# A change to a kernel

A Trainium2 kernel in Tile for eight cores. Each change is traced through the code before it is run; then its result is given, and at the end why.

## The inputs

From the reference program:

~~~python
kernel_name = 'mk_prb_d2_jaxref_r4_b24995'
~~~

The reference program's inputs, by name, type and shape, before any split over the cores:

~~~text
L0_attn_x: bfloat16 [8, 1024, 256]
L0_attn_A: bfloat16 [256, 16, 16]
L0_attn_Bm: bfloat16 [256, 16]
L0_attn_Cm: bfloat16 [256, 16]
L0_attn_Dm: bfloat16 [256]
L0_attn_ln_w: bfloat16 [256]
L0_attn_ln_b: bfloat16 [256]
L0_attn_W_out: bfloat16 [256, 256]
L0_attn_b_out: bfloat16 [256]
L0_ffn_router_weight: bfloat16 [8, 256]
L0_ffn_correction_bias: bfloat16 [8]
L0_ffn_w_gate: bfloat16 [8, 256, 128]
L0_ffn_w_up: bfloat16 [8, 256, 128]
L0_ffn_w_down: bfloat16 [8, 128, 256]
L0_ffn_sw_gate: bfloat16 [256, 128]
L0_ffn_sw_up: bfloat16 [256, 128]
L0_ffn_sw_down: bfloat16 [128, 256]
L1_attn_w_qkv: bfloat16 [768, 256]
L1_attn_w_o: bfloat16 [256, 256]
L1_ffn_wg: bfloat16 [256, 8]
L1_ffn_w1: bfloat16 [8, 256, 1024]
L1_ffn_b1: bfloat16 [8, 1024]
L1_ffn_w2: bfloat16 [8, 1024, 256]
L1_ffn_b2: bfloat16 [8, 256]
~~~

## The kernel

This version passes the check below.

~~~python
import numpy as np
import ml_dtypes
import concourse.bass as bass
from concourse import mybir
from concourse.libnrt import PhysicalAddress
from concourse.replica_groups import get_dma_mask_from_physical, logical_to_physical_core_id
from concourse.kernels.custom_comms.mesh import tile_mesh_allgather_device, tile_mesh_alltoall_device
F32 = mybir.dt.float32
F16 = mybir.dt.float16
BF = mybir.dt.bfloat16
I32 = mybir.dt.int32
OP = mybir.AluOpType
AF = mybir.ActivationFunctionType
AX = mybir.AxisListType
CORES = ("core_a", "core_b", "hbm")
ALL = [list(range(8))]
CAP = 192
HC = CAP // 2
ROUNDS = -(-(512 - CAP) // CAP)
EXTRA = ROUNDS * CAP
def input_shard_spec():
    return {
        "L0_attn_x": (CORES, None, None),
        "L0_attn_A": (CORES, None, None),
        "L0_attn_Bm": (CORES, None),
        "L0_attn_Cm": (CORES, None),
        "L0_attn_Dm": (CORES,),
    }
def kernel(tc, ins, outs):
    nc = tc.nc
    out = outs[0]
    sb = tc.tile_pool(name="sb", bufs=1)
    wk = tc.tile_pool(name="wk", bufs=2)
    ps = tc.tile_pool(name="ps", bufs=2, space=bass.MemoryType.PSUM)
    dr = tc.tile_pool(name="dr", bufs=1, space=bass.MemoryType.DRAM)
    with sb as sb, wk as wk, ps as ps, dr as dr:
        body(tc, nc, ins, out, sb, wk, ps, dr)
def body(tc, nc, ins, out, sb, wk, ps, dr):
    V, S, G, T = nc.vector, nc.scalar, nc.gpsimd, nc.tensor
    dma = nc.sync.dma_start
    def PS(tag, dt=F32, n=512):
        return ps.tile([128, n], dt, tag=tag, name="p_" + tag, bufs={"mm": 4, "tr": 2, "ac": 2}[tag])
    def small(shape, nm, dt=F32):
        return sb.tile(shape, dt, name=nm)
    def step(g, n=1):
        for _ in range(n):
            if next(g, "end") == "end":
                return False
        return True
    def run(g):
        for _ in g:
            pass
    man = tc.manual_schedule()
    man.__enter__()
    x_sb = sb.tile([128, 8, 256], BF, name="x_sb", tag="x_sb")
    xv = ins["L0_attn_x"][0].rearrange("(t p) d -> p t d", p=128)
    Ah = sb.tile([128, 4, 16], BF, name="Ah")
    dma(out=Ah[:], in_=ins["L0_attn_A"].rearrange("(g d) n m -> (d n) g m", g=4))
    ch16 = np.zeros((128, 128 + 8 + 128), np.float16)
    ch16[:, 0:128] = np.eye(128)
    ch16[:, 128:136] = (np.arange(128)[:, None] // 16 == np.arange(8)[None, :])
    ch16[:, 136:264] = np.triu(np.ones((128, 128)))
    chs = sb.tile([128, 264], F16, name="chs")
    S.dma_start(out=chs[:], in_=nc.inline_tensor(ch16, name="cst_h")[:, :])
    dma(out=x_sb[:, 0:4], in_=xv[:, 0:4])
    idh = chs[:, 0:128]
    mask8 = chs[:, 128:136]
    triu = chs[:, 136:264]
    idb = sb.tile([128, 128], BF, name="idb")
    dma(out=idb[:], in_=nc.inline_tensor(np.eye(128).astype(ml_dtypes.bfloat16), name="cst_b")[:, :])
    bc = sb.tile([8, 128], BF, name="bc")
    dma(out=bc[0:4, :], in_=ins["L0_attn_Bm"].rearrange("(g d) n -> g (d n)", g=4))
    dma(out=bc[4:8, :], in_=ins["L0_attn_Cm"].rearrange("(g d) n -> g (d n)", g=4))
    dma(out=x_sb[:, 4:8], in_=xv[:, 4:8])
    rw_n = sb.tile([8, 256], BF, name="rw_n")
    dma(out=rw_n[:], in_=ins["L0_ffn_router_weight"][:, :])
    cst = np.zeros((128, 8 + 8 + 8 + 8 + 8), np.float32)
    cst[:, 0:8] = 8 - np.arange(8)[None, :]
    cst[:, 8:16] = np.arange(8)[None, :] * CAP - 1
    cst[:, 16:24] = (np.arange(128)[:, None] // 16 == np.arange(8)[None, :])
    cst[:, 24:32] = np.arange(8)[None, :] * (EXTRA - CAP) + 7 * CAP
    cst[:, 32:40] = np.arange(8)[None, :] * EXTRA - CAP
    cf = sb.tile([128, 40], F32, name="cf")
    dma(out=cf[:], in_=nc.inline_tensor(cst, name="cst_f")[:, :])
    rev8 = cf[:, 0:8]
    ebase = cf[:, 8:16]
    mask8f = cf[:, 16:24]
    eover = cf[:, 24:32]
    ekey = cf[:, 32:40]
    cb_b = sb.tile([128, 8], BF, name="cb_b")
    dma(out=cb_b[:], in_=ins["L0_ffn_correction_bias"][:].unsqueeze(0).to_broadcast([128, 8]))
    Dh = sb.tile([1, 32], BF, name="Dh")
    dma(out=Dh[:], in_=ins["L0_attn_Dm"][:].unsqueeze(0))
    e127 = sb.tile([1, 128], F16, name="e127")
    dma(out=e127[:], in_=nc.inline_tensor((np.arange(128) == 127).astype(np.float16)[None, :], name="cst_e")[:, :])
    wg_sb = sb.tile([128, 9, 2, 128], BF, name="wg_sb", tag="wg")
    wu_sb = sb.tile([128, 9, 2, 128], BF, name="wu_sb", tag="wu")
    wd_sb = sb.tile([128, 9, 256], BF, name="wd_sb")
    dma(out=wg_sb[:, 8], in_=ins["L0_ffn_sw_gate"].rearrange("(p k) i -> p k i", p=128))
    dma(out=wu_sb[:, 8], in_=ins["L0_ffn_sw_up"].rearrange("(p k) i -> p k i", p=128))
    dma(out=wg_sb[:, 0:8], in_=ins["L0_ffn_w_gate"].rearrange("e (p k) i -> p e k i", p=128))
    dma(out=wu_sb[:, 0:8], in_=ins["L0_ffn_w_up"].rearrange("e (p k) i -> p e k i", p=128))
    dma(out=wd_sb[:, 0:8, :], in_=ins["L0_ffn_w_down"].rearrange("e i h -> i e h"))
    dma(out=wd_sb[:, 8, :], in_=ins["L0_ffn_sw_down"][:, :])
    wo_n = sb.tile([128, 2, 256], BF, name="wo_n")
    dma(out=wo_n[:], in_=ins["L0_attn_W_out"].rearrange("(k p) i -> p k i", p=128))
    lnb_n = sb.tile([4, 128], BF, name="lnb_n")
    dma(out=lnb_n[0:2, :], in_=ins["L0_attn_ln_w"].rearrange("(k p) -> k p", p=128))
    dma(out=lnb_n[2:4, :], in_=ins["L0_attn_ln_b"].rearrange("(k p) -> k p", p=128))
    bo = sb.tile([1, 256], BF, name="bo")
    dma(out=bo[:], in_=ins["L0_attn_b_out"][:].unsqueeze(0))
    wgt = sb.tile([128, 2, 8], BF, name="wgt")
    dma(out=wgt[:], in_=ins["L1_ffn_wg"].rearrange("(k p) e -> p k e", p=128))
    wv_n = sb.tile([128, 2, 256], BF, name="wv_n")
    dma(out=wv_n[:], in_=ins["L1_attn_w_qkv"][512:768, :].rearrange("(k p) d -> p k d", p=128))
    wo1_n = sb.tile([128, 2, 256], BF, name="wo1_n")
    dma(out=wo1_n[:], in_=ins["L1_attn_w_o"].rearrange("(k p) f -> p k f", p=128))
    b12_n = sb.tile([80, 128], BF, name="b12_n")
    dma(out=b12_n[0:64, :], in_=ins["L1_ffn_b1"].rearrange("e (k p) -> (e k) p", p=128))
    dma(out=b12_n[64:80, :], in_=ins["L1_ffn_b2"].rearrange("e (k p) -> (e k) p", p=128))
    iota = sb.tile([128, CAP], F16, name="iota")
    dma(out=iota[:], in_=nc.inline_tensor(np.tile(np.arange(CAP, dtype=np.float16), (128, 1)), name="cst_i")[:, :])
    pid = nc.sync.partition_id()
    lt = np.zeros((8, 128, 8), np.float32)
    for r in range(8):
        lt[r, :, :r] = 1.0
    ltm = small([128, 8], "ltm")
    dma(out=ltm[:], in_=nc.inline_tensor(lt, name="cst_lt")[bass.ds(pid, 1), :, :].rearrange("a p r -> (a p) r"))
    mhalf = sb.tile([128, 8], F32, name="mhalf")
    G.memset(mhalf[:], -0.5)
    warm = small([128, 1], "warm")
    S.activation(warm[:], mhalf[:, 0:1], AF.Silu)
    Vt = sb.tile([128, 4, 8, 128], F16, name="Vt", tag="Vt")
    V.memset(Vt[:, 0], 0.0)
    G.memset(Vt[:, 1:4], 0.0)
    def rstd(mv, rs, nm, n):
        ve = small([128, n], "ve" + nm)
        V.tensor_scalar(ve[:], mv[:, :, 1], 1e-5, None, OP.add)
        G.tensor_tensor(rs[:], ve[:], mhalf[:, 0:n], OP.pow)
    def stats(src, tiles, st, mv):
        for t in tiles:
            V.bn_stats(st[:, t, :], src(t))
            V.bn_aggr(mv[:, t, :], st[:, t, :])
    st0, mv0, rs0 = small([128, 8, 6], "st0"), small([128, 8, 2], "mv0"), small([128, 8], "rs0")
    nb0 = small([128, 8], "nb0")
    rs0p = small([128, 8], "rs0p")
    LA = wk.tile([128, 4, 128], F16, name="LA", tag="LA")
    LT = wk.tile([128, 4, 128], F16, name="LT", tag="LT")
    for q in range(2):
        V.tensor_tensor(LA[:, 2 * q:2 * q + 2].rearrange("p g (a m) -> p g a m", a=8), Ah[:, 2 * q:2 * q + 2].unsqueeze(2).to_broadcast([128, 2, 8, 16]),
                        mask8.unsqueeze(1).unsqueeze(3).to_broadcast([128, 2, 8, 16]), OP.mult)
    def stat0(t):
        V.bn_stats(st0[:, t, :], x_sb[:, t, :])
        V.bn_aggr(mv0[:, t, :], st0[:, t, :])
    def pow0(h):
        ve = small([128, 4], f"ve0{h}")
        V.tensor_scalar(ve[:], mv0[:, 4 * h:4 * h + 4, 1], 1e-5, None, OP.add)
        G.tensor_tensor(rs0[:, 4 * h:4 * h + 4], ve[:], mhalf[:, 0:4], OP.pow)
    stat0(0)
    stat0(1)
    onesb = sb.tile([128, 128], BF, name="onesb")
    G.memset(onesb[:], 1.0)
    zk = sb.tile([128, 32], BF, name="zk")
    G.memset(zk[:], 0.0)
    kd = dr.tile([256, 32], BF, name="kd")
    dma(out=kd[128:256, :], in_=zk[:])
    ones_h = sb.tile([128, 128], F16, name="ones_h")
    G.memset(ones_h[:], 1.0)
    Vk = sb.tile([128, 4, 128], F16, name="Vk")
    Wk = sb.tile([128, 4, 128], F16, name="Wk")
    bct = small([128, 8], "bct")
    Cbd = sb.tile([128, 4, 8], F16, name="Cbd")
    xTr = sb.tile([128, 2, 1024], BF, name="xTr", tag="xTr")
    rwT = sb.tile([128, 2, 8], BF, name="rwT")
    def raw_T(t):
        pt = PS("tr", BF, 1024)
        for j in range(2):
            for k in range(2):
                T.transpose(pt[:, (2 * k + j) * 128:(2 * k + j + 1) * 128], x_sb[:, t + j, k::2], idb[:])
        S.activation(xTr[:, :, t * 128:(t + 2) * 128], pt[:, 0:512].rearrange("p (k q) -> p k q", k=2), AF.Copy)
    for q in range(2):
        pt = PS("tr", F16, 1024)
        for g in range(2):
            T.transpose(pt[:, g * 128:(g + 1) * 128], LA[:, 2 * q + g, :], idh)
        S.activation(LT[:, 2 * q:2 * q + 2].rearrange("p g m -> p (g m)"), pt[:, 0:256], AF.Copy)
    pt = PS("tr", BF, 1024)
    T.transpose(pt[:, 0:8], bc[:], idb[0:8, 0:8])
    V.tensor_copy(bct[:], pt[:, 0:8])
    V.tensor_copy(Vk[:, :, 127], bct[:, 0:4])
    V.tensor_copy(Wk[:, :, 0], bct[:, 4:8])
    V.tensor_tensor(Cbd[:], mask8f.unsqueeze(1).to_broadcast([128, 4, 8]), bct[:, 4:8].unsqueeze(2).to_broadcast([128, 4, 8]), OP.mult)
    stat0(2)
    pw = {"LA": LA, "LT": LT}
    def kstep(p):
        LA, LT = pw["LA"], pw["LT"]
        nLA = wk.tile([128, 4, 128], F16, name="LA", tag="LA")
        nLT = wk.tile([128, 4, 128], F16, name="LT", tag="LT")
        for q in range(2):
            pa = PS("mm")
            for i in range(2):
                g = 2 * q + i
                if p < 64:
                    T.matmul(pa[:, i * 128:(i + 1) * 128], LT[:, g], LA[:, g], start=True, stop=True, skip_group_check=True)
                T.matmul(pa[:, 256 + i * 128:384 + i * 128], LA[:, g], LT[:, g], start=True, stop=True, skip_group_check=True)
            if p < 64:
                V.tensor_copy(nLA[:, 2 * q:2 * q + 2].rearrange("p g m -> p (g m)"), pa[:, 0:256])
            S.activation(nLT[:, 2 * q:2 * q + 2].rearrange("p g m -> p (g m)"), pa[:, 256:512], AF.Copy)
        pv = PS("ac")
        for g in range(4):
            T.matmul(pv[:, g * p:(g + 1) * p], LT[:, g], Vk[:, g, 128 - p:128], start=True, stop=True, skip_group_check=True)
        for g in range(4):
            T.matmul(pv[:, 256 + g * p:256 + (g + 1) * p], LA[:, g], Wk[:, g, 0:p], start=True, stop=True, skip_group_check=True)
        V.tensor_copy(Vk[:, :, 128 - 2 * p:128 - p], pv[:, 0:4 * p].rearrange("p (g m) -> p g m", g=4))
        S.activation(Wk[:, :, p:2 * p], pv[:, 256:256 + 4 * p].rearrange("p (g m) -> p g m", g=4), AF.Copy)
        pw["LA64"] = LA
        pw["LA"], pw["LT"] = nLA, nLT
    xs = sb.tile([128, 8, 8, 32], F16, name="xs", tag="xs")
    xh = sb.tile([128, 8, 256], F16, name="xh", tag="xh")
    def mk_xs(t):
        V.tensor_scalar(xs[:, :, t, :], x_sb[:, t, :].rearrange("p (s d) -> p s d", s=8), mv0[:, t, 0:1], rs0[:, t:t + 1], OP.subtract, OP.mult)
    def mk_xh(t):
        G.tensor_copy(xh[:, t, :].rearrange("p (s d) -> p s d", s=8), xs[:, :, t, :])
    xT = sb.tile([128, 2, 1024], F16, name="xT")
    def mk_xT(t):
        pt = PS("tr", F16, 1024)
        for j in range(2):
            for k in range(2):
                T.transpose(pt[:, (2 * k + j) * 128:(2 * k + j + 1) * 128], xh[:, t + j, k::2], idh)
        S.activation(xT[:, :, t * 128:(t + 2) * 128], pt[:, 0:512].rearrange("p (k q) -> p k q", k=2), AF.Copy)
    kstep(1)
    stat0(3)
    pow0(0)
    kstep(2)
    stat0(4)
    stat0(5)
    kstep(4)
    stat0(6)
    stat0(7)
    pow0(1)
    kstep(8)
    for t in range(4):
        mk_xs(t)
        mk_xh(t)
    kstep(16)
    for t in range(4, 8):
        mk_xs(t)
    xr = sb.tile([128, 8, 8, 32], F16, name="xr", tag="xr")
    tile_mesh_alltoall_device(tc, xr[:].rearrange("p r t d -> p r (t d)"), xs[:].rearrange("p r t d -> p r (t d)"), replica_groups=ALL)
    for t in range(4, 8):
        mk_xh(t)
    kstep(32)
    mk_xT(0)
    def top2(cur_, nt, nm, o0, o1, vals):
        for r_, s in enumerate((o0, o1)):
            m = small([128, nt], f"m{nm}{r_}")
            V.tensor_reduce(m[:], cur_, AX.X, OP.max)
            yield
            eq = small([128, nt, 8], f"eq{nm}{r_}")
            V.tensor_tensor(eq[:], cur_, m[:].unsqueeze(2).to_broadcast([128, nt, 8]), OP.is_ge)
            yield
            V.tensor_tensor(eq[:], eq[:], rev8.unsqueeze(1).to_broadcast([128, nt, 8]), OP.mult)
            yield
            f = small([128, nt], f"f{nm}{r_}")
            V.tensor_reduce(f[:], eq[:], AX.X, OP.max)
            yield
            V.tensor_tensor(s, eq[:], f[:].unsqueeze(2).to_broadcast([128, nt, 8]), OP.is_equal)
            yield
            vals.append(m)
            if r_ == 0:
                nxt = small([128, nt, 8], f"n{nm}")
                V.scalar_tensor_tensor(nxt[:], s, -1e30, cur_, OP.mult, OP.add)
                cur_ = nxt[:]
                yield
    cB, combs = [], []
    def router0():
        plg = PS("ac")
        for t in range(8):
            for k in range(2):
                T.matmul(plg[:, t * 8:(t + 1) * 8], xTr[:, k, t * 128:(t + 1) * 128], rwT[:, k, :], start=(k == 0), stop=(k == 1), skip_group_check=True)
        for k in range(2):
            T.matmul(plg[:, 64:72], onesb[:], rwT[:, k, :], start=(k == 0), stop=(k == 1), skip_group_check=True)
        rws = small([128, 8], "rws")
        V.tensor_copy(rws[:], plg[:, 64:72])
        yield
        lgm = small([128, 8, 8], "lgm")
        V.tensor_tensor(lgm[:], rws[:].unsqueeze(1).to_broadcast([128, 8, 8]), mv0[:, :, 0:1].to_broadcast([128, 8, 8]), OP.mult)
        yield
        V.tensor_tensor(lgm[:], plg[:, 0:64].rearrange("p (t e) -> p t e", t=8), lgm[:], OP.subtract)
        yield
        V.tensor_tensor(lgm[:], lgm[:], rs0[:].unsqueeze(2).to_broadcast([128, 8, 8]), OP.mult)
        yield
        sc = sb.tile([128, 8, 8], F32, name="sc")
        S.activation(sc[:], lgm[:], AF.Tanh, scale=0.5)
        V.tensor_scalar(sc[:], sc[:], 0.5, 0.5, OP.mult, OP.add)
        cbf = sb.tile([128, 8], F32, name="cbf")
        V.tensor_copy(cbf[:], cb_b[:])
        V.scalar_tensor_tensor(nb0[:], mv0[:, :, 0], -1.0, rs0[:], OP.mult, OP.mult)
        V.tensor_scalar(rs0p[:], rs0[:], 1.0, None, OP.add)
        yield
        ch = small([128, 8, 8], "ch")
        V.tensor_tensor(ch[:], sc[:], cbf[:].unsqueeze(1).to_broadcast([128, 8, 8]), OP.add)
        yield
        c4 = ch[:].rearrange("p t (g q r) -> p (t g) q r", g=2, q=2)
        pmx = small([128, 16, 2], "pmx")
        V.tensor_tensor(pmx[:], c4[:, :, :, 0], c4[:, :, :, 1], OP.max)
        psm = small([128, 16, 2], "psm")
        V.tensor_tensor(psm[:], c4[:, :, :, 0], c4[:, :, :, 1], OP.add)
        yield
        gs = small([128, 16], "gs")
        V.tensor_tensor(gs[:], pmx[:, :, 0], pmx[:, :, 1], OP.add)
        yield
        V.tensor_tensor(gs[:], gs[:], psm[:, :, 0], OP.max)
        yield
        V.tensor_tensor(gs[:], gs[:], psm[:, :, 1], OP.max)
        yield
        gs2 = gs[:].rearrange("p (t g) -> p t g", g=2)
        gm = small([128, 8, 2], "gm")
        V.tensor_tensor(gm[:, :, 0], gs2[:, :, 0], gs2[:, :, 1], OP.is_ge)
        V.tensor_tensor(gm[:, :, 1], gs2[:, :, 0], gs2[:, :, 1], OP.is_lt)
        yield
        mk = small([128, 8, 8], "mk")
        V.tensor_tensor(mk[:].rearrange("p t (g q) -> p t g q", g=2), ch[:].rearrange("p t (g q) -> p t g q", g=2),
                        gm[:].unsqueeze(3).to_broadcast([128, 8, 2, 4]), OP.mult)
        yield
        s0 = small([128, 8, 8], "s0A")
        s1 = small([128, 8, 8], "s1A")
        yield from top2(mk[:], 8, "A", s0[:], s1[:], [])
        sel = small([128, 8, 8], "sel")
        V.tensor_tensor(sel[:], s0[:], s1[:], OP.add)
        yield
        V.tensor_tensor(sel[:], sel[:], sc[:], OP.mult)
        yield
        den = small([128, 8], "den")
        V.tensor_reduce(den[:], sel[:], AX.X, OP.add)
        yield
        V.tensor_scalar(den[:], den[:], 1e-20, None, OP.add)
        yield
        V.reciprocal(den[:], den[:])
        yield
        comb = sb.tile([128, 8, 8], F16, name="comb")
        V.tensor_tensor(comb[:].rearrange("p e t -> p t e"), sel[:], den[:].unsqueeze(2).to_broadcast([128, 8, 8]), OP.mult)
        yield
        combs.append(comb)
    act = sb.tile([128, 9, 1024], F16, name="act", tag="act")
    def ffn0(h):
        hs = slice(h * 512, (h + 1) * 512)
        for e in (8, 0, 1, 2, 3, 4, 5, 6, 7):
            pg = PS("mm")
            pu = PS("mm")
            for k in range(2):
                T.matmul(pg[:], wg_sb[:, e, k, :], xT[:, k, hs], start=(k == 0), stop=(k == 1))
            sg = wk.tile([128, 512], F16, name="sg", tag="sg")
            S.activation(sg[:], pg[:], AF.Silu)
            yield
            for k in range(2):
                T.matmul(pu[:], wu_sb[:, e, k, :], xT[:, k, hs], start=(k == 0), stop=(k == 1))
            V.tensor_tensor(act[:, e, hs], sg[:], pu[:], OP.mult)
            yield
    def actmul(h, e):
        hs = slice(h * 512, (h + 1) * 512)
        (G if e % 2 else V).tensor_tensor(act[:, e, hs], act[:, e, hs], cB[h][0][:, e, :], OP.mult)
    r0 = router0()
    f0 = ffn0(0)
    f1 = ffn0(1)
    kstep(64)
    L128 = pw["LT"]
    pk = PS("ac")
    for g in range(4):
        T.matmul(pk[:, g * 8:(g + 1) * 8], Vk[:, g, :], Cbd[:, g, :], start=(g == 0), stop=False, skip_group_check=True)
    T.matmul(pk[:, 0:32], e127[:], Dh[:], start=False, stop=True, skip_group_check=True)
    kr = sb.tile([128, 32], BF, name="kr")
    V.tensor_copy(kr[:], pk[:, 0:32])
    dma(out=kd[0:128, :], in_=kr[:])
    Tp = sb.tile([128, 128, 32], BF, name="Tp", tag="Tp")
    kd_ap = kd[:, :]
    dma(out=Tp[:], in_=bass.AP(kd_ap.tensor, kd_ap.offset, [[32, 128], [32, 128], [1, 32]]))
    for q in range(2):
        pt = PS("tr", F16, 1024)
        for i in range(2):
            T.transpose(pt[:, i * 128:(i + 1) * 128], Vk[:, 2 * q + i, :], idh)
        for i in range(2):
            diag = bass.AP(Vt[:].tensor, Vt[:, 2 * q + i, 0, 0:1].offset, [list(Vt[:].ap[0]), [144, 8], [1, 16]])
            S.activation(diag, pt[:, i * 128:(i + 1) * 128].rearrange("p (a b) -> p a b", a=8), AF.Copy)
    Wt = sb.tile([128, 4, 128], F16, name="Wt")
    V.tensor_copy(Wt[:, :, 1:128], Wk[:, :, 127:0:-1])
    pwl = PS("tr")
    for g in range(4):
        T.matmul(pwl[:, g:g + 1], pw["LA64"][:, g], Wk[:, g, 64:65], start=True, stop=True, skip_group_check=True)
    V.tensor_copy(Wt[:, :, 0], pwl[:, 0:4])
    Wbd = sb.tile([128, 8, 4, 128], F16, name="Wbd", tag="Wbd")
    def mk_Wbd(c, act_=False):
        if act_:
            S.activation(Wbd[:, c].rearrange("p g t -> p (g t)"), Wt[:].rearrange("p g t -> p (g t)"), AF.Copy, scale=mask8f[:, c:c + 1])
        else:
            V.tensor_scalar(Wbd[:, c], Wt[:], mask8f[:, c:c + 1], None, OP.mult)
    raw_T(0)
    for c in range(4):
        mk_Wbd(c)
    raw_T(2)
    Ssb = sb.tile([128, 4, 8, 8], F32, name="Ssb")
    pS = PS("ac")
    for g in range(4):
        for d in range(8):
            T.matmul(pS[:, g * 64:(g + 1) * 64], Vt[:, g, d, :], xr[:, :, :, g * 8 + d], start=(d == 0), stop=(d == 7), skip_group_check=True)
    V.tensor_copy(Ssb[:].rearrange("p g b c -> p (g b c)"), pS[:, 0:256])
    H = sb.tile([128, 4, 8, 8], F16, name="H")
    G.memset(H[:, :, :, 0:1], 0.0)
    V.tensor_copy(H[:, :, :, 1], Ssb[:, :, :, 0])
    pr = PS("tr", BF, 1024)
    for k in range(2):
        T.transpose(pr[:, k * 8:k * 8 + 8], rw_n[:, k::2], idb[0:8, 0:8])
    for c in range(1, 7):
        ph = PS("ac")
        for g in range(4):
            T.matmul(ph[:, g * 8:(g + 1) * 8], L128[:, g], H[:, g, :, c], start=True, stop=True, skip_group_check=True)
        V.tensor_tensor(H[:, :, :, c + 1], ph[:, 0:32].rearrange("p (g b) -> p g b", g=4), Ssb[:, :, :, c], OP.add)
        if c == 1:
            V.tensor_copy(rwT[:].rearrange("p k e -> p (k e)"), pr[:, 0:16])
        if c < 3:
            raw_T(2 * c + 2)
            mk_Wbd(c + 3)
        elif c < 5:
            mk_xT(2 * c - 4)
            mk_Wbd(c + 3)
        else:
            step(r0, 3)
            step(f0, 1)
    woT = sb.tile([128, 2, 256], BF, name="woT")
    wo1T = sb.tile([128, 2, 256], BF, name="wo1T")
    PT = sb.tile([128, 2, 256], F32, name="PT")
    lnf = small([128, 4], "lnf")
    b1T = small([128, 80], "b1T")
    boh = sb.tile([1, 256], F16, name="boh")
    ys = sb.tile([128, 8, 8, 32], F16, name="ys", tag="ys")
    for g in range(4):
        py = PS("mm")
        for d in range(8):
            T.matmul(py[:, d * 64:(d + 1) * 64], Tp[:, :, g * 8 + d], xr[:, :, :, g * 8 + d], start=(d == 0), stop=False, skip_group_check=True)
        for d in range(8):
            T.matmul(py[:, d * 64:(d + 1) * 64], Wbd[:, d, g, :], H[:, g].rearrange("p b c -> p (b c)"), start=False, stop=(d == 7), skip_group_check=True)
        o_ = ys[:, :, :, g * 8:(g + 1) * 8].rearrange("p b c d -> p (b c) d")
        i_ = py[:, :].rearrange("p (d q) -> p q d", d=8)
        if g == 3:
            V.tensor_copy(o_, i_)
        else:
            S.activation(o_, i_, AF.Copy)
        step(r0, 2)
    yr = sb.tile([128, 8, 8, 32], F16, name="yr", tag="yr")
    tile_mesh_alltoall_device(tc, yr[:].rearrange("p r t d -> p r (t d)"), ys[:].rearrange("p r t d -> p r (t d)"), replica_groups=ALL)
    mk_xT(6)
    for _ in range(6):
        step(f0, 1)
        step(r0, 3)
    run(r0)
    step(f0, 1)
    pt = PS("tr", F16, 1024)
    T.transpose(pt[0:64, 0:128], combs[0][:].rearrange("p e t -> p (e t)"), idh)
    cT = sb.tile([64, 128], F16, name="cT")
    V.tensor_copy(cT[:], pt[0:64, 0:128])
    cd = dr.tile([64, 128], F16, name="cd")
    dma(out=cd[:, :], in_=cT[:])
    cdv = cd[:, :].rearrange("(e t) q -> e (t q)", e=8).unsqueeze(0)
    for h in range(2):
        cB.append((sb.tile([128, 8, 512], F16, name=f"cB{h}", tag="cB" if h == 0 else "Vt"), cdv[:, :, h * 512:(h + 1) * 512].to_broadcast([128, 8, 512])))
    for h in range(2):
        dma(out=cB[h][0][:], in_=cB[h][1])
    w1_sb, w2_sb = [], []
    tags = ["ys"] + [None] * 7 + ["xs", "xr", "xTr", "xh", None, None, "yr", "cB"]
    for e in range(8):
        a = sb.tile([128, 2, 1024], BF, name=f"w1_{e}", tag=tags[2 * e] or f"w1_{e}")
        b = sb.tile([128, 8, 256], BF, name=f"w2_{e}", tag=tags[2 * e + 1] or f"w2_{e}")
        w1_sb.append(a)
        w2_sb.append(b)
    def load_experts(es):
        for e in es:
            dma(out=w1_sb[e][:], in_=ins["L1_ffn_w1"][e].rearrange("(k p) h -> p k h", p=128))
            dma(out=w2_sb[e][:], in_=ins["L1_ffn_w2"][e].rearrange("(k p) m -> p k m", p=128))
    load_experts(range(4))
    xd = [dr.tile([8 * CAP, 256], F16, name=f"xd{h}") for h in range(2)]
    zx = sb.tile([128, 256], F16, name="zx")
    V.memset(zx[:], 0.0)
    for h in range(2):
        dma(out=xd[h][:, :].rearrange("(q p) d -> p q d", p=128), in_=zx[:].unsqueeze(1).to_broadcast([128, 8 * CAP // 128, 256]))
    x1 = sb.tile([128, 8, 256], F32, name="x1")
    st2, mv2, rs2 = small([128, 8, 6], "st2"), small([128, 8, 2], "mv2"), [small([128, 4], f"rs2{h}") for h in range(2)]
    yg = sb.tile([128, 8, 2, 128], F16, name="yg", tag="Wbd")
    def ln2(h):
        for t in range(4 * h, 4 * h + 4):
            V.bn_stats(st2[:, t, :], yr[:, :, t, :])
            V.bn_aggr(mv2[:, t, :], st2[:, t, :])
            yield
        rstd(mv2[:, 4 * h:4 * h + 4], rs2[h], f"2{h}", 4)
    yns = {}
    def mk_yn(t):
        yn = wk.tile([128, 256], F16, name="yn", tag="yn", bufs=4)
        V.tensor_scalar(yn[:].rearrange("p (r d) -> p r d", r=8), yr[:, :, t, :], mv2[:, t, 0:1], rs2[t // 4][:, t % 4:t % 4 + 1], OP.subtract, OP.mult)
        yns[t] = yn
    def gelu(t):
        pt = PS("tr", F16, 1024)
        for k in range(2):
            T.transpose(pt[:, k * 128:(k + 1) * 128], yns[t][:, k * 128:(k + 1) * 128], idh)
        for k in range(2):
            S.activation(yg[:, t, k, :], pt[:, k * 128:(k + 1) * 128][:, ::-1], AF.Gelu, bias=lnf[:, 2 + k:3 + k], scale=lnf[:, k:k + 1])
    st1 = [small([128, 4, 6], f"st1{h}") for h in range(2)]
    mv1 = [small([128, 4, 2], f"mv1{h}") for h in range(2)]
    rs1 = [small([128, 4], f"rs1{h}") for h in range(2)]
    accs, xxs = {}, {}
    def mk_xx(t):
        xxs[t] = wk.tile([128, 256], F32, name="xx", tag="xx", bufs=4)
        S.activation(xxs[t][:], x_sb[:, t, :], AF.Identity, bias=nb0[:, t:t + 1], scale=rs0p[:, t:t + 1])
    def down_a(t):
        ts_ = slice(t * 128, (t + 1) * 128)
        accs[t] = acc = PS("ac" if t < 2 else "mm")[:, 0:256]
        T.matmul(acc, ones_h[0:1, 0:128], boh[:], start=True, stop=False)
        for e in (8, 0, 2, 4, 6, 1, 3, 5, 7):
            T.matmul(acc, act[:, e, ts_], wd_sb[:, e, :], start=False, stop=False)
    def down_b(t):
        acc = accs[t]
        for k in range(2):
            T.matmul(acc, yg[:, t, k, :], woT[:, k, :], start=False, stop=(k == 1))
        V.tensor_tensor(x1[:, t, :], acc, xxs[t][:], OP.add)
        V.bn_stats(st1[t // 4][:, t % 4, :], x1[:, t, :])
        V.bn_aggr(mv1[t // 4][:, t % 4, :], st1[t // 4][:, t % 4, :])
    xh1 = [sb.tile([128, 4, 256], F16, name=f"xh1{h}", tag="Tp" if h == 0 else "xh11") for h in range(2)]
    ss = [sb.tile([128, 4, 16], F16, name=f"ss{h}") for h in range(2)]
    cum = [small([128, 4, 16], f"cum{h}") for h in range(2)]
    xsum = [small([128, 2, 4], f"xsum{h}") for h in range(2)]
    sl = [small([128, 4, 8], f"sl{h}") for h in range(2)]
    sv = [small([128, 4, 8], f"sv{h}") for h in range(2)]
    cnt = [small([128, 16], f"cnt{h}") for h in range(2)]
    lv = [[], []]
    def route(h):
        rstd(mv1[h], rs1[h], f"1{h}", 4)
        yield
        xl1s = []
        for j in range(4):
            t = 4 * h + j
            xn1 = wk.tile([128, 256], F32, name="xn1", tag="xn1")
            V.tensor_scalar(xn1[:], x1[:, t, :], mv1[h][:, j, 0:1], rs1[h][:, j:j + 1], OP.subtract, OP.mult)
            S.activation(xh1[h][:, j, :], xn1[:], AF.Copy)
            xl1 = wk.tile([128, 256], F16, name="xl1", tag="xl1", bufs=4)
            G.tensor_tensor(xl1[:], xn1[:], xh1[h][:, j, :], OP.subtract)
            xl1s.append(xl1)
            yield
        plg1 = PS("ac")
        for j in range(4):
            pt = PS("tr", F16, 1024)
            for k in range(2):
                T.transpose(pt[:, k * 128:(k + 1) * 128], xh1[h][:, j, k * 128:(k + 1) * 128], idh)
            for k in range(2):
                T.transpose(pt[:, 256 + k * 128:256 + (k + 1) * 128], xl1s[j][:, k * 128:(k + 1) * 128], idh)
            xt1 = wk.tile([128, 512], F16, name="xt1", tag="xt1")
            if j % 2:
                V.tensor_copy(xt1[:], pt[:, 0:512])
            else:
                S.activation(xt1[:], pt[:, 0:512], AF.Copy)
            yield
            for i in range(4):
                T.matmul(plg1[:, j * 8:(j + 1) * 8], xt1[:, i * 128:(i + 1) * 128], wgt[:, i % 2, :], start=(i == 0), stop=(i == 3), skip_group_check=True)
            yield
        lg1 = small([128, 4, 8], f"lg1{h}")
        V.tensor_copy(lg1[:].rearrange("p t e -> p (t e)"), plg1[:, 0:32])
        yield
        yield from top2(lg1[:], 4, f"B{h}", ss[h][:, :, 0:8], ss[h][:, :, 8:16], lv[h])
        pcu = PS("ac")
        for j in range(4):
            T.matmul(pcu[:, j * 16:j * 16 + 16], triu, ss[h][:, j, :], start=True, stop=(j == 0), skip_group_check=True)
            for j2 in range(j):
                T.matmul(pcu[:, j * 16:j * 16 + 16], ones_h[:], ss[h][:, j2, :], start=False, stop=(j2 == j - 1), skip_group_check=True)
        V.tensor_copy(cum[h][:].rearrange("p t e -> p (t e)"), pcu[:, 0:64])
        for j in range(4):
            T.matmul(pcu[:, 64:80], ones_h[:], ss[h][:, j, :], start=(j == 0), stop=(j == 3), skip_group_check=True)
        for j in range(4):
            for k in range(2):
                T.matmul(pcu[:, 80 + k * 4 + j:81 + k * 4 + j], xh1[h][:, j, k * 128:(k + 1) * 128], ones_h[:, 0:1], start=True, stop=True, skip_group_check=True)
        se = small([128, 4, 8], f"se{h}")
        V.tensor_tensor(se[:], ss[h][:, :, 0:8], ss[h][:, :, 8:16], OP.add)
        V.tensor_tensor(sl[h][:], cum[h][:, :, 0:8], cum[h][:, :, 8:16], OP.add)
        V.tensor_tensor(se[:], se[:], sl[h][:], OP.mult)
        V.tensor_scalar(sv[h][:], se[:], -1.0, None, OP.add)
        V.tensor_copy(cnt[h][:], pcu[:, 64:80])
        V.tensor_copy(xsum[h][:], pcu[:, 80:88].rearrange("p (k t) -> p k t", k=2))
        yield
    def prep(src, dst, i):
        pt = PS("tr", BF, 1024)
        for o in range(2):
            T.transpose(pt[:, o * 128:(o + 1) * 128], src[:, o, i * 128:(i + 1) * 128], idb[:])
        S.activation(dst[:, i, :], pt[:, 0:256], AF.Copy)
    l0_ = ln2(0)
    for j in range(4):
        step(l0_, 1)
        step(f0, 1)
        prep((wo_n, wo1_n)[j // 2], (woT, wo1T)[j // 2], j % 2)
    run(l0_)
    pt = PS("tr", BF, 1024)
    T.transpose(pt[:, 0:4], lnb_n[:], idb[0:4, 0:4])
    V.tensor_copy(lnf[:], pt[:, 0:4])
    V.tensor_copy(boh[:], bo[:])
    step(f0, 1)
    for t in range(2):
        mk_yn(t)
    step(f0, 1)
    for t in range(2, 4):
        mk_yn(t)
    l1_ = ln2(1)
    for j in range(4):
        step(l1_, 1)
        step(f0, 1)
    run(l1_)
    run(f0)
    step(f1, 6)
    for t in range(4):
        mk_xx(t)
    for e in range(8):
        actmul(0, e)
    man.__exit__(None, None, None)
    gelu(0)
    gelu(1)
    down_a(0)
    gelu(2)
    down_a(1)
    gelu(3)
    for t in range(4, 8):
        mk_yn(t)
    down_a(2)
    gelu(4)
    down_a(3)
    gelu(5)
    for t in range(4):
        down_b(t)
    gelu(6)
    gelu(7)
    ra = route(0)
    run(ra)
    run(f1)
    for e in (1, 0, 3, 2, 5, 4, 7, 6):
        actmul(1, e)
    for t in range(4, 8):
        mk_xx(t)
    load_experts(range(4, 8))
    pb = PS("tr", BF, 1024)
    T.transpose(pb[:, 0:80], b12_n[:], idb[0:80, 0:80])
    V.tensor_copy(b1T[:], pb[:, 0:80])
    for t in range(4, 8):
        down_a(t)
        down_b(t)
    for k in range(2):
        pp = PS("mm")
        for f in range(2):
            T.matmul(pp[:, 0:256], wv_n[:, f, k * 128:(k + 1) * 128], wo1T[:, f, :], start=(f == 0), stop=(f == 1))
        V.tensor_copy(PT[:, k, :], pp[:, 0:256])
    gidx = [sb.tile([128, 4, 2], I32, name=f"gidx{h}") for h in range(2)]
    g0 = [small([128, 4], f"g0{h}") for h in range(2)]
    first = [small([128, 4], f"first{h}") for h in range(2)]
    gearly = [sb.tile([128, 4], I32, name=f"gearly{h}") for h in range(2)]
    def gates(h):
        gd = small([128, 4], f"gd{h}")
        V.tensor_tensor(gd[:], lv[h][0][:], lv[h][1][:], OP.subtract)
        S.activation(g0[h][:], gd[:], AF.Tanh, scale=0.5)
        V.tensor_scalar(g0[h][:], g0[h][:], 0.5, 0.5, OP.mult, OP.add)
    def places(h):
        w_ = small([128, 4, 8], f"w_{h}")
        V.tensor_scalar(w_[:], sl[h][:], float(CAP), None, OP.is_gt)
        V.tensor_tensor(w_[:], w_[:], eover.unsqueeze(1).to_broadcast([128, 4, 8]), OP.mult)
        V.tensor_tensor(w_[:], w_[:], sl[h][:], OP.add)
        V.tensor_tensor(w_[:], w_[:], ebase.unsqueeze(1).to_broadcast([128, 4, 8]), OP.add)
        rk = []
        for k in range(2):
            w2_ = small([128, 4, 8], f"w2{h}{k}")
            r_ = small([128, 4], f"r_{h}{k}")
            V.tensor_tensor(w2_[:], w_[:], ss[h][:, :, 8 * k:8 * k + 8], OP.mult)
            V.tensor_reduce(r_[:], w2_[:], AX.X, OP.add)
            rk.append(r_)
        V.tensor_tensor(first[h][:], rk[0][:], rk[1][:], OP.is_lt)
        rlo, rhi = small([128, 4], f"rlo{h}"), small([128, 4], f"rhi{h}")
        V.tensor_tensor(rlo[:], rk[0][:], rk[1][:], OP.min)
        V.tensor_tensor(rhi[:], rk[0][:], rk[1][:], OP.max)
        V.tensor_copy(gidx[h][:, :, 0], rlo[:])
        V.tensor_copy(gidx[h][:, :, 1], rhi[:])
        V.tensor_scalar(rlo[:], rlo[:], float(7 * CAP - 1), None, OP.min)
        V.tensor_copy(gearly[h][:], rlo[:])
        sc_ = []
        for j in range(4):
            for k in range(2):
                d_ = G.indirect_dma_start(out=xd[h][:, :], out_offset=bass.IndirectOffsetOnAxis(ap=gidx[h][:, j, k:k + 1], axis=0),
                                     in_=xh1[h][:, j, :], in_offset=None, bounds_check=8 * CAP - 1, oob_is_err=False)
                for p_ in sc_:
                    tc.declare_no_dep(d_.ins, p_, reason="rows of different tokens")
                sc_.append(d_.ins)
    yd = [dr.tile([8 * (CAP + EXTRA), 256], BF, name=f"yd{h}") for h in range(2)]
    def one_hot(j, col):
        o_ = wk.tile([128, CAP], F16, name=f"oh{j}", tag=f"oh{j}")
        V.tensor_scalar(o_[:], iota[:], col, None, OP.is_equal)
        return o_
    def slots_pe(h, oh):
        px = PS("mm")
        for k in range(2):
            for j in range(4):
                T.matmul(px[:, k * CAP:(k + 1) * CAP], xh1[h][:, j, k * 128:(k + 1) * 128], oh[j][:], start=(j == 0), stop=(j == 3), skip_group_check=True)
        return px
    def slots_load(h, e):
        xsl = wk.tile([128, 2, 256], F16, name="xsl", tag="LA")[0:HC]
        dma(out=xsl[:], in_=xd[h][e * CAP:(e + 1) * CAP, :].rearrange("(j p) d -> p j d", p=HC))
        return xsl
    def slots_T(xsl):
        px = PS("tr", F16, 1024)
        for k in range(2):
            for j in range(2):
                T.transpose(px[:, k * CAP + j * HC:k * CAP + (j + 1) * HC], xsl[:, j, k * 128:(k + 1) * 128], idh[0:HC, 0:HC])
        return px
    def layer1(px, w1, b_, hb=None):
        xg = wk.tile([128, 2, CAP], F16, name="xg", tag="xg")
        S.activation(xg[:].rearrange("p k c -> p (k c)"), px[:, 0:2 * CAP], AF.Copy)
        if hb is None:
            hb = wk.tile([128, 8, CAP], BF, name="hb", tag="hb")
        for m in range(0, 8, 2):
            ph = PS("mm")
            for i in range(2):
                for k in range(2):
                    T.matmul(ph[:, i * CAP:(i + 1) * CAP], w1[:, k, (m + i) * 128:(m + i + 1) * 128], xg[:, k, :], start=(k == 0), stop=(k == 1), skip_group_check=True)
            S.activation(hb[:, m, :], ph[:, 0:CAP], AF.Relu, bias=b_[:, m:m + 1])
            V.tensor_scalar(hb[:, m + 1, :], ph[:, CAP:2 * CAP], b_[:, m + 1:m + 2], 0.0, OP.add, OP.max)
        return hb
    def layer2(hb, w2, b_, between=None):
        py = PS("mm")
        for o in range(2):
            for m in range(8):
                T.matmul(py[:, o * CAP:(o + 1) * CAP], w2[:, m, o * 128:(o + 1) * 128], hb[:, m, :], start=(m == 0), stop=(m == 7), skip_group_check=True)
            if between and not o:
                between()
        yT = wk.tile([128, 2, CAP], BF, name="yT", tag="yT")
        S.activation(yT[:, 0, :], py[:, 0:CAP], AF.Identity, bias=b_[:, 0:1])
        V.tensor_scalar(yT[:, 1, :], py[:, CAP:2 * CAP], b_[:, 1:2], None, OP.add)
        return yT
    def back(yT, rows):
        pt = PS("tr", BF, 1024)
        for j in range(2):
            for o in range(2):
                T.transpose(pt[0:HC, (2 * j + o) * 128:(2 * j + o + 1) * 128], yT[:, o, j * HC:(j + 1) * HC], idb[:])
        yt = wk.tile([128, 2, 256], BF, name="yt", tag="LT")[0:HC]
        V.tensor_copy(yt[:].rearrange("p j d -> p (j d)"), pt[0:HC, 0:512])
        dma(out=rows, in_=yt[:])
    def ffn1(h, npe):
        hbs, yts, xsl = {}, {}, {}
        def l1(e):
            if e < npe:
                px = slots_pe(h, [one_hot(j, sv[h][:, j, e:e + 1]) for j in range(4)])
            else:
                px = slots_T(xsl[e])
            hbs[e] = layer1(px, w1_sb[e], b1T[:, e * 8:e * 8 + 8])
            for e2 in ([0, 1, 2] if e == 0 else []) + [e + 2]:
                if npe <= e2 < 8 and e2 not in xsl:
                    xsl[e2] = slots_load(h, e2)
        def bk(e):
            back(yts[e], yd[h][e * CAP:(e + 1) * CAP, :].rearrange("(j p) d -> p j d", p=HC))
        if npe == 0:
            xsl[0] = slots_load(h, 0)
            xsl[1] = slots_load(h, 1)
        yield
        l1(0)
        yield
        for e in range(8):
            if e < 7:
                l1(e + 1)
                yield
            yts[e] = layer2(hbs[e], w2_sb[e], b1T[:, 64 + 2 * e:66 + 2 * e], e and (lambda: bk(e - 1)))
            yield
        bk(7)
    gv = [small([128, 4, 2], f"gv{h}") for h in range(2)]
    av = small([128, 256], "av")
    base = x1
    def capacity():
        cn2 = small([128, 16], "cn2")
        V.tensor_tensor(cn2[:], cnt[0][:], cnt[1][:], OP.add)
        call = small([128, 8, 16], "call")
        tile_mesh_allgather_device(tc, call[:], cn2[:], "R p f -> S p R f", replica_groups=ALL)
        ctmp = small([128, 8, 16], "ctmp")
        V.tensor_tensor(ctmp[:], call[:], ltm[:].unsqueeze(2).to_broadcast([128, 8, 16]), OP.mult)
        prior = small([128, 16], "prior")
        V.tensor_reduce(prior[:], ctmp[:].rearrange("p r f -> p f r"), AX.X, OP.add)
        tot0 = small([128, 8], "tot0")
        V.tensor_reduce(tot0[:], call[:, :, 0:8].rearrange("p r f -> p f r"), AX.X, OP.add)
        V.tensor_tensor(prior[:, 8:16], prior[:, 8:16], tot0[:], OP.add)
        for h in range(2):
            if h:
                V.tensor_tensor(prior[:], prior[:], cnt[0][:], OP.add)
            g1 = small([128, 4], f"g1{h}")
            V.tensor_scalar(g1[:], g0[h][:], -1.0, 1.0, OP.mult, OP.add)
            pos = small([128, 4, 16], f"pos{h}")
            V.tensor_tensor(pos[:], cum[h][:], prior[:].unsqueeze(1).to_broadcast([128, 4, 16]), OP.add)
            V.tensor_scalar(pos[:], pos[:], 2048.0, None, OP.is_le)
            V.tensor_tensor(pos[:], pos[:], ss[h][:], OP.mult)
            vl = small([128, 4, 2], f"vl{h}")
            V.tensor_reduce(vl[:], pos[:].rearrange("p t (k e) -> p t k e", k=2), AX.X, OP.add)
            V.tensor_tensor(vl[:, :, 0], vl[:, :, 0], g0[h][:], OP.mult)
            V.tensor_tensor(vl[:, :, 1], vl[:, :, 1], g1[:], OP.mult)
            gd_ = small([128, 4], f"gdf{h}")
            V.tensor_tensor(gd_[:], vl[:, :, 0], vl[:, :, 1], OP.subtract)
            V.tensor_tensor(gd_[:], gd_[:], first[h][:], OP.mult)
            V.tensor_tensor(gv[h][:, :, 0], vl[:, :, 1], gd_[:], OP.add)
            V.tensor_tensor(gv[h][:, :, 1], vl[:, :, 0], gd_[:], OP.subtract)
        xst = small([128, 2, 2], "xst")
        for h in range(2):
            V.tensor_reduce(xst[:, :, h], xsum[h][:], AX.X, OP.add)
        xsv = small([128, 2], "xsv")
        V.tensor_tensor(xsv[:], xst[:, :, 0], xst[:, :, 1], OP.add)
        pav = PS("ac")
        for k in range(2):
            T.matmul(pav[:, 0:256], xsv[:, k:k + 1].to_broadcast([128, 128]), PT[:, k, :], start=(k == 0), stop=(k == 1))
        V.tensor_copy(av[:], pav[:, 0:256])
        for t in range(8):
            G.tensor_tensor(base[:, t, :], x1[:, t, :], av[:], OP.add)
    fin = sb.tile([128, 8, 256], BF, name="fin", tag="wg")
    ylo = {}
    def gather(y_, rows, idx):
        G.indirect_dma_start(out=y_[:], out_offset=None, in_=rows, in_offset=bass.IndirectOffsetOnAxis(ap=idx, axis=0))
    def combine(tiles):
        for t in tiles:
            h, j = t // 4, t % 4
            if t not in ylo:
                ylo[t] = wk.tile([128, 256], BF, name="yk0", tag="yk0", bufs=4)
                gather(ylo[t], yd[h][:, :], gidx[h][:, j, 0:1])
            yhi = wk.tile([128, 256], BF, name="yk1", tag="yk1", bufs=4)
            gather(yhi, yd[h][:, :], gidx[h][:, j, 1:2])
            V.scalar_tensor_tensor(base[:, t, :], ylo[t][:], gv[h][:, j, 0:1], base[:, t, :], OP.mult, OP.add)
            V.scalar_tensor_tensor(fin[:, t, :], yhi[:], gv[h][:, j, 1:2], base[:, t, :], OP.mult, OP.add)
    def store(every, t0, n):
        for r in range(8):
            dma(out=out[r, t0 * 128:(t0 + n) * 128].rearrange("(t p) d -> p t d", p=128), in_=every[:, r, :].rearrange("p (t d) -> p t d", t=n))
    def collect(pieces):
        ev = [every[:, :, (t0 - 4) * 256:(t0 - 4 + n) * 256] for t0, n in pieces]
        with tc.collective(replica_groups=ALL, shared_outs=[every[:]], sems=len(pieces)) as tcc:
            for i, (t0, n) in enumerate(pieces):
                for arm in tc.SwitchCoreId([mybir.EngineType.Pool], n=256):
                    rank, node = arm.logical % 8, arm.node_id_4
                    phys = [logical_to_physical_core_id(arm.logical - rank + r, node) for r in range(8)]
                    root = PhysicalAddress.from_phys(phys[0], node_id=node)
                    if rank:
                        tcc.remote_dma(ev[i][:, rank, :], fin[:, t0:t0 + n, :].rearrange("p t d -> p (t d)"), remote_sem=tcc.sems[i],
                                       pid=root.pnc, routing_id=root.rid, dma_engine_mask=get_dma_mask_from_physical(phys[rank], phys[0]))
                    else:
                        if i == 0:
                            tcc.wait_entry_barrier(synchronizes=[every[:]])
                        tcc.wait_inc(tcc.sems[i], sum(bin(get_dma_mask_from_physical(phys[r], phys[0])).count("1") for r in range(1, 8)), acquire=[ev[i]])
        for i, (t0, n) in enumerate(pieces):
            dma(out=out[0, t0 * 128:(t0 + n) * 128].rearrange("(t p) d -> p t d", p=128), in_=fin[:, t0:t0 + n, :])
            for r in range(1, 8):
                dma(out=out[r, t0 * 128:(t0 + n) * 128].rearrange("(t p) d -> p t d", p=128), in_=ev[i][:, r, :].rearrange("p (t d) -> p t d", t=n))
    mxc = []
    def fullest(h):
        cs = small([128, 8], f"cs{h}")
        V.tensor_tensor(cs[:], cnt[h][:, 0:8], cnt[h][:, 8:16], OP.add)
        cm = small([128, 1], f"cm{h}")
        V.tensor_reduce(cm[:], cs[:], AX.X, OP.max)
        cmi = sb.tile([128, 1], I32, name=f"cmi{h}")
        V.tensor_copy(cmi[:], cm[:])
        mxc.append(nc.values_load(cmi[0:1, 0:1], min_val=0, max_val=512))
    def overflow(h):
        with tc.If(mxc[h] > CAP):
            key = small([128, 4, 2], f"key{h}")
            ov, kw = small([128, 4, 8], f"ov{h}"), small([128, 4, 8], f"kw{h}")
            V.tensor_scalar(ov[:], sl[h][:], float(CAP), None, OP.is_gt)
            V.tensor_tensor(kw[:], sl[h][:], ekey.unsqueeze(1).to_broadcast([128, 4, 8]), OP.add)
            V.tensor_tensor(ov[:], ov[:], kw[:], OP.mult)
            for k in range(2):
                V.tensor_tensor(kw[:], ov[:], ss[h][:, :, 8 * k:8 * k + 8], OP.mult)
                V.tensor_reduce(key[:, :, k], kw[:], AX.X, OP.add)
            V.tensor_scalar(key[:], key[:], -1.0, None, OP.add)
            wt = sb.tile([128, 2, 2048], BF, name=f"wt{h}", tag="Vt")
            bcur = small([128, 10], f"bcur{h}")
            hbx = sb.tile([128, 8, CAP], BF, name=f"hbx{h}", tag="wu")
            rows = yd[h][8 * CAP:8 * (CAP + EXTRA), :].rearrange("(e r j p) d -> r e p j d", r=ROUNDS, j=2, p=HC)
            with tc.For_i(0, 8, 1) as e:
                w1, w2 = wt[:, 0].rearrange("p (k h) -> p k h", k=2), wt[:, 1].rearrange("p (k m) -> p k m", k=8)
                dma(out=w1, in_=ins["L1_ffn_w1"][bass.ds(e, 1)].rearrange("a (k p) h -> p (a k) h", p=128))
                dma(out=w2, in_=ins["L1_ffn_w2"][bass.ds(e, 1)].rearrange("a (k p) m -> p (a k) m", p=128))
                V.tensor_copy(bcur[:, 0:8], b1T[:, bass.ds(e * 8, 8)])
                V.tensor_copy(bcur[:, 8:10], b1T[:, bass.ds(e * 2 + 64, 2)])
                for rnd in range(ROUNDS):
                    oh = []
                    for j in range(4):
                        o_ = one_hot(j, key[:, j, 0:1])
                        V.scalar_tensor_tensor(o_[:], iota[:], key[:, j, 1:2], o_[:], OP.is_equal, OP.add)
                        oh.append(o_)
                    yT = layer2(layer1(slots_pe(h, oh), w1, bcur, hbx), w2, bcur[:, 8:10])
                    back(yT, rows[rnd][bass.ds(e, 1)].rearrange("e p j d -> p (e j) d"))
                    V.tensor_scalar(key[:], key[:], float(-CAP), None, OP.add)
            for t in ylo:
                if t // 4 == h:
                    gather(ylo[t], yd[h][:, :], gidx[h][:, t % 4, 0:1])
    places(0)
    fullest(0)
    run(route(1))
    g0_ = ffn1(0, 3)
    step(g0_, 6)
    places(1)
    run(g0_)
    gates(0)
    gates(1)
    g1_ = ffn1(1, 0)
    step(g1_, 2)
    overflow(0)
    fullest(1)
    step(g1_, 1)
    capacity()
    combine([0, 1, 2, 3])
    every = sb.tile([128, 8, 1024], BF, name="every", tag="act")
    tile_mesh_allgather_device(tc, every[:], fin[:, 0:4, :].rearrange("p t d -> p (t d)"), "R p f -> S p R f", replica_groups=ALL)
    store(every, 0, 4)
    step(g1_, 14)
    for t in range(4, 8):
        ylo[t] = wk.tile([128, 256], BF, name="yk0", tag="yk0", bufs=4)
        gather(ylo[t], yd[1][0:7 * CAP, :], gearly[1][:, t - 4:t - 3])
    run(g1_)
    overflow(1)
    combine([4, 5, 6, 7])
    collect([(4, 2), (6, 2)])
~~~

## The check

Each version is built for the chip and then run in the instruction-level simulator with its race detector on. The run must end, and the outputs must be finite and agree with the reference within bounds. A version can fail by a data race, a semaphore race, a deadlock, NaN or inf, wrong values, a read of memory that it has not written, or a refusal by the build. The simulator fills memory that was never written with NaN and refuses most reads of bytes that still belong to an earlier tile. Tile gives a tile its slot at its first write; tiles of one tag take their slots in the order in which the code first writes them, while other ready work may be reordered; a deadlock over slots is found when the kernel is built.

## Change 1, to the kernel above

~~~diff
--- before.py
+++ after.py
@@ -708,9 +708,12 @@
             for j in range(2):
                 T.transpose(px[:, k * CAP + j * HC:k * CAP + (j + 1) * HC], xsl[:, j, k * 128:(k + 1) * 128], idh[0:HC, 0:HC])
         return px
-    def layer1(px, w1, b_, hb=None):
-        xg = wk.tile([128, 2, CAP], F16, name="xg", tag="xg")
-        S.activation(xg[:].rearrange("p k c -> p (k c)"), px[:, 0:2 * CAP], AF.Copy)
+    def take(px, xg=None):
+        if xg is None:
+            xg = wk.tile([128, 2, CAP], F16, name="xg", tag="xg")
+        S.activation(xg[:, :, :].rearrange("p k c -> p (k c)"), px[:, 0:2 * CAP], AF.Copy)
+        return xg
+    def layer1(xg, w1, b_, hb=None):
         if hb is None:
             hb = wk.tile([128, 8, CAP], BF, name="hb", tag="hb")
         for m in range(0, 8, 2):
@@ -741,29 +744,34 @@
         V.tensor_copy(yt[:].rearrange("p j d -> p (j d)"), pt[0:HC, 0:512])
         dma(out=rows, in_=yt[:])
     def ffn1(h, npe):
-        hbs, yts, xsl = {}, {}, {}
+        xgs, hbs, yts, xsl, ohs = {}, {}, {}, {}, {}
+        def fetch(e):
+            if npe <= e < 8:
+                xsl[e] = slots_load(h, e)
+            elif e < npe:
+                ohs[e] = [one_hot(j, sv[h][:, j, e:e + 1]) for j in range(4)]
+        def x_(e):
+            if e < 8:
+                xgs[e] = take(slots_pe(h, ohs[e]) if e < npe else slots_T(xsl[e]))
+                fetch(e + 2)
         def l1(e):
-            if e < npe:
-                px = slots_pe(h, [one_hot(j, sv[h][:, j, e:e + 1]) for j in range(4)])
-            else:
-                px = slots_T(xsl[e])
-            hbs[e] = layer1(px, w1_sb[e], b1T[:, e * 8:e * 8 + 8])
-            for e2 in ([0, 1, 2] if e == 0 else []) + [e + 2]:
-                if npe <= e2 < 8 and e2 not in xsl:
-                    xsl[e2] = slots_load(h, e2)
+            hbs[e] = layer1(xgs[e], w1_sb[e], b1T[:, e * 8:e * 8 + 8])
         def bk(e):
             back(yts[e], yd[h][e * CAP:(e + 1) * CAP, :].rearrange("(j p) d -> p j d", p=HC))
-        if npe == 0:
-            xsl[0] = slots_load(h, 0)
-            xsl[1] = slots_load(h, 1)
-        yield
+        fetch(0)
+        fetch(1)
+        yield
+        x_(0)
+        x_(1)
         l1(0)
         yield
         for e in range(8):
             if e < 7:
                 l1(e + 1)
                 yield
-            yts[e] = layer2(hbs[e], w2_sb[e], b1T[:, 64 + 2 * e:66 + 2 * e], e and (lambda: bk(e - 1)))
+            yts[e] = layer2(hbs[e], w2_sb[e], b1T[:, 64 + 2 * e:66 + 2 * e], lambda: x_(e + 2))
+            if e:
+                bk(e - 1)
             yield
         bk(7)
     gv = [small([128, 4, 2], f"gv{h}") for h in range(2)]
@@ -868,7 +876,7 @@
             V.tensor_scalar(key[:], key[:], -1.0, None, OP.add)
             wt = sb.tile([128, 2, 2048], BF, name=f"wt{h}", tag="Vt")
             bcur = small([128, 10], f"bcur{h}")
-            hbx = sb.tile([128, 8, CAP], BF, name=f"hbx{h}", tag="wu")
+            hbx = sb.tile([128, 10, CAP], BF, name=f"hbx{h}", tag="wu")
             rows = yd[h][8 * CAP:8 * (CAP + EXTRA), :].rearrange("(e r j p) d -> r e p j d", r=ROUNDS, j=2, p=HC)
             with tc.For_i(0, 8, 1) as e:
                 w1, w2 = wt[:, 0].rearrange("p (k h) -> p k h", k=2), wt[:, 1].rearrange("p (k m) -> p k m", k=8)
@@ -882,7 +890,7 @@
                         o_ = one_hot(j, key[:, j, 0:1])
                         V.scalar_tensor_tensor(o_[:], iota[:], key[:, j, 1:2], o_[:], OP.is_equal, OP.add)
                         oh.append(o_)
-                    yT = layer2(layer1(slots_pe(h, oh), w1, bcur, hbx), w2, bcur[:, 8:10])
+                    yT = layer2(layer1(take(slots_pe(h, oh), hbx[:, 8:10, :]), w1, bcur, hbx[:, 0:8, :]), w2, bcur[:, 8:10])
                     back(yT, rows[rnd][bass.ds(e, 1)].rearrange("e p j d -> p (e j) d"))
                     V.tensor_scalar(key[:], key[:], float(-CAP), None, OP.add)
             for t in ylo:
~~~

### Trace

1. Hunks in order.
 - Hunk 1 splits `layer1`. `take(px, xg=None)` copies PSUM `px[:, 0:2*CAP]` to an F16 tile of tag `xg`, or to a given AP. `layer1` now receives the copied operand.
 - Hunk 2 rewrites `ffn1`. New dicts `xgs` and `ohs`; `fetch` makes one-hots (tags `oh0`..`oh3`, 2 buffers each) or loads `xsl` (tag `LA`, 2 buffers). `x_(e)` takes slots through PSUM `mm` or `tr`. `x_(e+2)` runs inside `layer2(e)`, and `bk(e-1)` moves after `layer2(e)`.
 - Hunk 3 widens `hbx` from 8 to 10 rows of CAP, BF, tag `wu`.
 - Hunk 4 passes `hbx[:, 8:10, :]` to `take` and `hbx[:, 0:8, :]` to `layer1` in the overflow loop.

2. Names and indices for h=0, npe=3. `fetch(0)` and `fetch(1)` take the `elif e < npe` arm and fill `ohs[0]`, `ohs[1]`. `x_(0)` reads `ohs[0]`, then `fetch(2)` fills `ohs[2]`. `x_(1)` reads `ohs[1]`, then `fetch(3)` loads `xsl[3]`. In `layer2(0)`, `x_(2)` reads `ohs[2]` and loads `xsl[4]`. In `layer2(1)`, `x_(3)` reads `xsl[3]` and loads `xsl[5]`. In `layer2(5)`, `x_(7)` reads `xsl[7]`, and `fetch(9)` matches neither arm. For e=6 and e=7, `if e < 8` stops `x_(8)` and `x_(9)`. Each key exists before its read. The lambda's `e` is called within the same trip, so late binding changes nothing.

3. One-hot slots: can `ohs[2]` wait on a reader issued later? Tags have 2 buffers; the third tile of `oh0` takes the slot of `ohs[0]`, whose last reader is `slots_pe` in `x_(0)`, written just above `fetch(e + 2)`. Overflow's `one_hot` comes after `run(g0_)`, and `ffn1(1, 0)` makes none, so nothing there is held.

4. `LA` slots. For h=1: `fetch(0)`, `fetch(1)` fill both. `x_(0)` transposes `xsl[0]` and then `fetch(2)` takes its slot; `x_(1)` then `fetch(3)` likewise. In `layer2(2)`, `x_(4)` reads `xsl[4]` and then loads `xsl[6]`. Never more than two are live. At the hand-over between halves, `xsl[7]` of h=0 is read in `layer2(5)` before h=1 begins. During overflow(0), `xsl[2]` and `xsl[3]` hold both slots; does the block allocate tag `LA`? Its names are `oh*`, `yT`, `yt` (tag `LT`) and fixed tiles, so it does not wait there.

5. `xg` slots. `x_(0)` and `x_(1)` fill both buffers before `l1(0)`. The third, `xgs[2]`, is written in `layer2(0)`, and replaces `xgs[0]`, read by `l1(0)`. Middle trip: `xgs[5]` in `layer2(3)` replaces `xgs[3]`, whose reader `l1(3)` was issued in trip e=2. Last: `xgs[7]` in `layer2(5)` replaces `xgs[5]`, read by `l1(5)` in trip 4. No later reader is needed.
 The dangerous point is `overflow(0)` after `step(g1_, 2)`: `xgs[1]` is still unread because `l1(1)` comes on the third step. Had the overflow taken tag `xg`, its second trip would need that slot. The line `take(slots_pe(h, oh), hbx[:, 8:10, :])` avoids the tag entirely, so this deadlock does not arise.

6. `yT` and `hb`. `yts[e]` is now written before `bk(e-1)` is issued, so `yts[e-1]` and `yts[e]` are both live: two tiles on two buffers. `yts[2]` needs the slot of `yts[0]`, read by `bk(0)` issued at the end of trip 1. Enough, with no spare. At overflow(0) no `yts` of h=1 exists yet, since `layer2(0)` is the fourth step; those of h=0 were read by `run(g0_)`. `hb`: `l1(e+1)` replaces `hbs[e-1]`, read by `layer2(e-1)` in the preceding trip.

7. PSUM. In `layer2`, `py` has 2·192 = 384 fp32 columns, 1536 bytes, one bank. The o=0 chain ends with `stop` at m=7, then `between()` issues transposes to another `tr` tile or matmuls to another `mm` tile, then o=1 starts with `start=True` in `py`. The Trainium skill's PSUM page says a first matmul clears bits over the bank but not data; o=0's sum is finished, so it keeps its values. `px` sits in another bank. Could `mm` run out with `py` open? `px` is a second of four, and its reader is the copy in `take`, which needs no PSUM. `tr`: `px` is read by that same copy before `back`'s `pt`.

8. DRAM ordering and step counts. Yields before: one, one, then 7·2+1, that is 17; after: the same. So `step(g1_, 2)`, `1`, `14` total 17, ending after trip 7's yield. `bk(6)` is issued in trip 7 before that yield, so `gather(ylo[t], yd[1][0:7 * CAP, :], ...)` sees rows 0 to 1343 written; `bk(7)` follows in `run(g1_)`, and the later gathers use full `yd`. Loads from `xd[0]` start in `x_(1)`, after `places(0)`; loads from `xd[1]` start at g1_'s first step, after `places(1)`. `sv[0]` comes from `route(0)`, long before.

9. `hbx`. Size 10·192·2 = 3840 bytes per partition; the tag's `wu_sb` needs 9·2·128·2 = 4608, so no growth. Rows 8 and 9 begin at byte 3072, aligned, and `"p k c -> p (k c)"` on them is contiguous. `xg[:, :, :]` works on tile and AP alike. Who writes rows 8:10 before the first read? `take`'s activation, just before `layer1`'s matmuls. Rows 0:8 are written by the Relu pair before `layer2` reads them. Across two rounds and eight experts the single buffer is rewritten after reads of the same tile, an ordering Tile tracks.

10. Dtype: `hbx` is BF, so overflow slots are now rounded from fp32 to bf16 where they used to be F16. Is it legal and accurate? `w1` is BF, so both matmul operands are now BF. Rounding is at most 2^-9 relative on activations of order one, on overflow rows only, and the hidden layer and `yT` are already BF. Routing is decided earlier from `xh1` and `xl1`, so no choice flips. The check's bounds are not printed, but this error resembles those already present.

11. Weighing. No missing name, unreleased slot or unwritten byte was found. The riskiest access is the overflow block between g1_'s steps while `xgs[1]`, `xsl[2]` and `xsl[3]` are held; the `hbx[:, 8:10, :]` operand closes it. The remaining doubts are the two-tile `yT` margin, which step 6 shows sufficient, and the bf16 rounding. The forecast is that it will pass.

Verdict before the run: it passes the check (chance of passing: 88 in 100).

### Result

The version passed the check.

## Why change 1 passed

A near version deadlocked:

~~~text
concourse.bass_interp.DeadlockException: Deadlock detected!
Tile xsl_2625 (needed by I-2626, InstDMACopy from kernel.py::703) is waiting for a slot of tag 'LA' of pool 'wk' (bufs=2); all of that tag's slots are held by xsl_2210, xsl_2219.
Tile xg_2302 (needed by I-2250, BassTileConditionalBlock from kernel.py::866) is waiting for a slot of tag 'xg' (without tag= or offset=, a tile's tag is its name) of pool 'wk' (bufs=2); only 1 of that tag's slots is held (by xg_2217), but this control-flow block can't start until as many are free as its body uses.
If the tiles on a line above must be live at the same time, raise bufs= for their tag or give some of them another tag.
[cut]
~~~

From that version to this one:

~~~diff
--- before.py
+++ after.py
@@ -709,7 +709,8 @@
                 T.transpose(px[:, k * CAP + j * HC:k * CAP + (j + 1) * HC], xsl[:, j, k * 128:(k + 1) * 128], idh[0:HC, 0:HC])
         return px
-    def take(px):
-        xg = wk.tile([128, 2, CAP], F16, name="xg", tag="xg")
-        S.activation(xg[:].rearrange("p k c -> p (k c)"), px[:, 0:2 * CAP], AF.Copy)
+    def take(px, xg=None):
+        if xg is None:
+            xg = wk.tile([128, 2, CAP], F16, name="xg", tag="xg")
+        S.activation(xg[:, :, :].rearrange("p k c -> p (k c)"), px[:, 0:2 * CAP], AF.Copy)
         return xg
     def layer1(xg, w1, b_, hb=None):
@@ -876,5 +877,5 @@
             wt = sb.tile([128, 2, 2048], BF, name=f"wt{h}", tag="Vt")
             bcur = small([128, 10], f"bcur{h}")
-            hbx = sb.tile([128, 8, CAP], BF, name=f"hbx{h}", tag="wu")
+            hbx = sb.tile([128, 10, CAP], BF, name=f"hbx{h}", tag="wu")
             rows = yd[h][8 * CAP:8 * (CAP + EXTRA), :].rearrange("(e r j p) d -> r e p j d", r=ROUNDS, j=2, p=HC)
             with tc.For_i(0, 8, 1) as e:
@@ -890,5 +891,5 @@
                         V.scalar_tensor_tensor(o_[:], iota[:], key[:, j, 1:2], o_[:], OP.is_equal, OP.add)
                         oh.append(o_)
-                    yT = layer2(layer1(take(slots_pe(h, oh)), w1, bcur, hbx), w2, bcur[:, 8:10])
+                    yT = layer2(layer1(take(slots_pe(h, oh), hbx[:, 8:10, :]), w1, bcur, hbx[:, 0:8, :]), w2, bcur[:, 8:10])
                     back(yT, rows[rnd][bass.ds(e, 1)].rearrange("e p j d -> p (e j) d"))
                     V.tensor_scalar(key[:], key[:], float(-CAP), None, OP.add)
~~~

The weak point is `overflow(0)`, issued after `step(g1_, 2)`. The second of those steps runs `x_(0)`, `x_(1)` and `l1(0)`, so `xgs[1]` is written but stays unread until `l1(1)` in the next step, which the code writes after the block. Tag `xg` has two slots.

In the near version `take(px)` always allocated from `xg`, including in the two `rnd` rounds inside the `tc.If`. Its message states the rule: the block "can't start until as many are free as its body uses", while xg_2217, likely `xgs[1]`, held one. The message's other line fits: xsl_2210 and xsl_2219, likely `xsl[2]` and `xsl[3]`, kept both `LA` slots, because their transposes come in `x_(2)` and `x_(3)`, written after the block; xsl_2625 is then likely a later load of that half.

Here `take(slots_pe(h, oh), hbx[:, 8:10, :])` skips the allocation, so the block uses no slot of `xg`. The two added rows make `hbx` 10·192·2 = 3840 bytes per partition, under the 4608 of `wu_sb` in the same tag. `take` writes rows 8:10 before `layer1` reads them, and `hbx[:, 0:8, :]` holds the hidden layer apart from them.

On a chip. No chip run of this version is shown, and a pass in the simulator leaves that open.

The trace in hindsight. Step 5 decided it: it found `xgs[1]` live across the block and named the operand that avoids the tag. Two details are false.

Step 5 says "its second trip would need that slot"; by the message the block could not start at all until enough slots for its whole body were free.

Step 10 says "at most 2^-9 relative"; bf16 has 8 significant bits, so rounding to nearest errs by up to 2^-8.

Step 10 also rested on unprinted bounds. The pass settles the slot doubts, including the two-tile `yT` margin. Whether the inputs ever take the overflow branch is not printed, so its bf16 rounding may not have been exercised.

To carry over. When software pipelining leaves a tile unread across a `tc.If` block that does not itself use that tile, check that the tag has as many free slots as the whole block body uses, or give the block storage from another tag.
